# A change to a kernel

A Trainium2 kernel in Tile for eight cores. Each change is traced through the code before it is run; then its result is given, and at the end why.

## The reference

~~~python
import numpy as np
import jax
import jax.numpy as jnp
def _softmax(x, axis=-1):
    return jax.nn.softmax(x, axis=axis)
def _gelu(x):
    return jax.nn.gelu(x, approximate=True)
def _silu(x):
    return jax.nn.silu(x)
def _sigmoid(x):
    return jax.nn.sigmoid(x)
def _layernorm(x, axis=-1, eps=1e-05):
    m = jnp.mean(x, axis=axis, keepdims=True)
    v = jnp.var(x, axis=axis, keepdims=True)
    return (x - m) / jnp.sqrt(v + eps)
def _scatter_add(tgt, idx, src, axis=0):
    return tgt.at[idx].add(src)
def _segment_sum(src, seg, n):
    return jax.ops.segment_sum(src, seg, n)
kernel_name = 'mk_seq_preln_d1_jaxref_r8_db6601'
def setup_float32(seed: int=0):
    np.random.seed(seed)
    _w = jnp.asarray
    def _L0_attn_setup():
        import math
        import jax, jax.numpy as jnp
        import numpy as np
        D_MODEL = 512
        N_HEADS = 32
        N_KV_HEADS = 8
        D_HEAD = D_MODEL // N_HEADS
        GROUP = N_HEADS // N_KV_HEADS
        ROPE = dict(rope_theta=500000.0, factor=32.0, hi_freq_factor=4.0, lo_freq_factor=1.0, original_context_length=1024)
        def _rope_cos_sin(head_dim, pos, dtype):
            idx = jnp.arange(0, head_dim, 2, dtype=jnp.float32) / head_dim
            freq = 1.0 / (2.0 * math.pi) * ROPE['rope_theta'] ** (-idx)
            factor, lo, hi = (ROPE['factor'], ROPE['lo_freq_factor'], ROPE['hi_freq_factor'])
            L0 = ROPE['original_context_length']
            freq_low, freq_high = (lo / L0, hi / L0)
            freq_scaled = jnp.where(freq < freq_low, freq / factor, freq)
            smooth = jnp.clip((L0 * freq - lo) / (hi - lo), 0.0, 1.0)
            freq_smooth = (1.0 - smooth) * (freq / factor) + smooth * freq
            is_mid = (freq >= freq_low) & (freq <= freq_high)
            freq = jnp.where(is_mid, freq_smooth, freq_scaled)
            phase = 2.0 * math.pi * pos.astype(jnp.float32)[:, None] * freq[None, :]
            emb = jnp.concatenate([phase, phase], axis=-1)
            return (jnp.cos(emb).astype(dtype), jnp.sin(emb).astype(dtype))
        def _rotate_half(x):
            h = x.shape[-1] // 2
            return jnp.concatenate([-x[..., h:], x[..., :h]], axis=-1)
        key = jax.random.key(0)
        ks = jax.random.split(key, 5)
        B, T = (1, 256)
        s = 0.02
        return {'resid': jax.random.normal(ks[0], (B, T, D_MODEL), jnp.float32), 'Wq': jax.random.normal(ks[1], (D_MODEL, D_MODEL), jnp.float32) * s, 'Wk': jax.random.normal(ks[2], (D_MODEL, N_KV_HEADS * D_HEAD), jnp.float32) * s, 'Wv': jax.random.normal(ks[3], (D_MODEL, N_KV_HEADS * D_HEAD), jnp.float32) * s, 'Wo': jax.random.normal(ks[4], (D_MODEL, D_MODEL), jnp.float32) * s}
    _L0_attn_in = _L0_attn_setup()
    def _L0_ffn_setup():
        import jax, jax.numpy as jnp
        import numpy as np
        D = 512
        F = 1376
        B, S = (4, 256)
        key = jax.random.key(0)
        k_x, k_g, k_u, k_d = jax.random.split(key, 4)
        scale = 0.02
        return {'x': jax.random.normal(k_x, (B, S, D), dtype=jnp.float32), 'W_gate': jax.random.normal(k_g, (F, D), dtype=jnp.float32) * scale, 'W_up': jax.random.normal(k_u, (F, D), dtype=jnp.float32) * scale, 'W_down': jax.random.normal(k_d, (D, F), dtype=jnp.float32) * scale}
    _L0_ffn_in = _L0_ffn_setup()
    _d = {'L0_attn_resid': _L0_attn_in['resid'], 'L0_attn_Wq': _L0_attn_in['Wq'], 'L0_attn_Wk': _L0_attn_in['Wk'], 'L0_attn_Wv': _L0_attn_in['Wv'], 'L0_attn_Wo': _L0_attn_in['Wo'], 'L0_ffn_W_gate': _L0_ffn_in['W_gate'], 'L0_ffn_W_up': _L0_ffn_in['W_up'], 'L0_ffn_W_down': _L0_ffn_in['W_down']}
    _x0 = _d['L0_attn_resid']
    _d['L0_attn_resid'] = jax.random.normal(jax.random.fold_in(jax.random.key(0), 1), (4, 512, 512), dtype=_x0.dtype)
    del _x0
    return _d
def reference_float32(L0_attn_resid, L0_attn_Wq, L0_attn_Wk, L0_attn_Wv, L0_attn_Wo, L0_ffn_W_gate, L0_ffn_W_up, L0_ffn_W_down):
    def _L0_attn_ref(resid, Wq, Wk, Wv, Wo):
        import math
        import jax, jax.numpy as jnp
        import numpy as np
        D_MODEL = 512
        N_HEADS = 32
        N_KV_HEADS = 8
        D_HEAD = D_MODEL // N_HEADS
        GROUP = N_HEADS // N_KV_HEADS
        ROPE = dict(rope_theta=500000.0, factor=32.0, hi_freq_factor=4.0, lo_freq_factor=1.0, original_context_length=1024)
        def _rope_cos_sin(head_dim, pos, dtype):
            idx = jnp.arange(0, head_dim, 2, dtype=jnp.float32) / head_dim
            freq = 1.0 / (2.0 * math.pi) * ROPE['rope_theta'] ** (-idx)
            factor, lo, hi = (ROPE['factor'], ROPE['lo_freq_factor'], ROPE['hi_freq_factor'])
            L0 = ROPE['original_context_length']
            freq_low, freq_high = (lo / L0, hi / L0)
            freq_scaled = jnp.where(freq < freq_low, freq / factor, freq)
            smooth = jnp.clip((L0 * freq - lo) / (hi - lo), 0.0, 1.0)
            freq_smooth = (1.0 - smooth) * (freq / factor) + smooth * freq
            is_mid = (freq >= freq_low) & (freq <= freq_high)
            freq = jnp.where(is_mid, freq_smooth, freq_scaled)
            phase = 2.0 * math.pi * pos.astype(jnp.float32)[:, None] * freq[None, :]
            emb = jnp.concatenate([phase, phase], axis=-1)
            return (jnp.cos(emb).astype(dtype), jnp.sin(emb).astype(dtype))
        def _rotate_half(x):
            h = x.shape[-1] // 2
            return jnp.concatenate([-x[..., h:], x[..., :h]], axis=-1)
        B, T, _ = resid.shape
        q = (resid @ Wq).reshape(B, T, N_HEADS, D_HEAD).transpose(0, 2, 1, 3)
        k = (resid @ Wk).reshape(B, T, N_KV_HEADS, D_HEAD).transpose(0, 2, 1, 3)
        v = (resid @ Wv).reshape(B, T, N_KV_HEADS, D_HEAD).transpose(0, 2, 1, 3)
        cos, sin = _rope_cos_sin(D_HEAD, jnp.arange(T), resid.dtype)
        cos = cos[None, None]
        sin = sin[None, None]
        q = q * cos + _rotate_half(q) * sin
        k = k * cos + _rotate_half(k) * sin
        qg = q.reshape(B, N_KV_HEADS, GROUP, T, D_HEAD)
        att = jnp.einsum('bhgqd,bhkd->bhgqk', qg.astype(jnp.float32), k.astype(jnp.float32)) / math.sqrt(D_HEAD)
        causal = jnp.tril(jnp.ones((T, T), dtype=bool))
        att = jnp.where(causal[None, None, None], att, -jnp.inf)
        probs = jax.nn.softmax(att, axis=-1).astype(resid.dtype)
        ctx = jnp.einsum('bhgqk,bhkd->bhgqd', probs, v)
        out = ctx.reshape(B, N_HEADS, T, D_HEAD).transpose(0, 2, 1, 3).reshape(B, T, D_MODEL)
        return out @ Wo
    def _L0_ffn_ref(x, W_gate, W_up, W_down):
        import jax, jax.numpy as jnp
        import numpy as np
        D = 512
        F = 1376
        B, S = (4, 256)
        out_shape = x.shape[:-1] + (W_down.shape[0],)
        xt = x.reshape(-1, x.shape[-1])
        up = xt @ W_up.T
        gate = jax.nn.silu(xt @ W_gate.T)
        y = gate * up @ W_down.T
        return y.reshape(out_shape)
    x = L0_attn_resid
    x = x + _L0_attn_ref(_layernorm(x, axis=-1), L0_attn_Wq, L0_attn_Wk, L0_attn_Wv, L0_attn_Wo)
    x = x + _L0_ffn_ref(_layernorm(x, axis=-1), L0_ffn_W_gate, L0_ffn_W_up, L0_ffn_W_down)
    return x
_drawn_inputs = setup_float32
def setup_float32(seed=0):
    import zlib
    import numpy as np
    out = dict(_drawn_inputs(seed))
    spreads = {}
    factors = {'L0_attn_Wq': 8.0, 'L0_attn_Wk': 8.0}
    for name, (base, spread) in spreads.items():
        noise = np.random.default_rng([zlib.crc32(name.encode()), seed]).standard_normal(out[name].shape)
        drawn = base * np.exp(spread * noise) if base else spread * noise
        out[name] = jnp.asarray(drawn.astype(out[name].dtype))
    for name, factor in factors.items():
        out[name] = (out[name] * factor).astype(out[name].dtype)
    return out
def setup_inputs():
    return {k: jnp.asarray(v).astype(jnp.bfloat16) for k, v in setup_float32(0).items()}
def reference(**inputs):
    out = reference_float32(**{k: v.astype(jnp.float32) for k, v in inputs.items()})
    return jax.tree.map(lambda v: v.astype(jnp.bfloat16), out)
~~~

## The kernel

This version passes the check below. Parts that the changes do not touch are left out, as marked.

~~~python
import math
import ml_dtypes
import numpy as np
import concourse.bass as bass
from concourse import mybir
ACT = mybir.ActivationFunctionType
ALU = mybir.AluOpType
AX = mybir.AxisListType
BF = mybir.dt.bfloat16
F32 = mybir.dt.float32
NEG = -1.0e30
GROUPS = [list(range(8))]
FT = [128] * 10 + [96]
T_COS, T_SIN, T_CQ, T_MN = 0, 256, 512, 768
T_W = 896
C_ID, C_S, C_RM, C_K1, C_COS, C_SIN = 0, 128, 640, 644, 645, 1157
C_A, C_W = 645, 1669
# ... lines 18 to 25 left out
def _rope_tables(pos):
    theta, factor, hi, lo, l0 = 500000.0, 32.0, 4.0, 1.0, 1024
    f32 = np.float32
    idx = np.arange(0, 16, 2, dtype=f32) / f32(16)
    freq = (f32(1.0 / (2.0 * math.pi)) * np.power(f32(theta), -idx)).astype(f32)
    scaled = np.where(freq < f32(lo / l0), freq / f32(factor), freq)
    smooth = np.clip((f32(l0) * freq - f32(lo)) / f32(hi - lo), 0.0, 1.0).astype(f32)
    fsm = (1.0 - smooth) * (freq / f32(factor)) + smooth * freq
    mid = (freq >= f32(lo / l0)) & (freq <= f32(hi / l0))
# ... lines 35 to 40 left out
def _tables():
    t = np.zeros((2, 128, T_W), np.float32)
    for h in range(2):
        i = np.arange(256)
        pos = 128 * (i // 64) + 64 * h + i % 64
        cos, sin = _rope_tables(pos)
        t[h, :, T_COS : T_COS + 256] = np.tile(cos.T, (8, 1))
        t[h, :, T_SIN : T_SIN + 256] = np.tile(sin.T, (8, 1))
        t[h, 16::32, T_CQ : T_CQ + 256] = -4.0 * _shift(pos)
        p, q = np.arange(128)[:, None], np.arange(128)[None, :] % 64
        t[h, :, T_MN : T_MN + 128] = np.where(p <= 64 * h + q, 3.0e38, 0.0)
    c = np.zeros((128, C_W), np.float32)
    c[:, C_ID : C_ID + 128] = np.eye(128)
    rot = np.zeros((128, 128), np.float32)
    for g in range(8):
        for d in range(8):
            rot[16 * g + d + 8, 16 * g + d] = -1.0
            rot[16 * g + d, 16 * g + d + 8] = 1.0
    for s in range(2):
        sel = np.zeros((128, 128), np.float32)
        for g in range(s, 8, 2):
            for d in range(16):
                sel[16 * g + d, 32 * (g // 2) + d] = 1.0
        c[:, C_S + 256 * s : C_S + 256 * s + 128] = sel
        c[:, C_S + 256 * s + 128 : C_S + 256 * s + 256] = rot @ sel
    for gi in range(4):
        c[32 * gi : 32 * gi + 32, C_RM + gi] = 1.0
    c[16::32, C_K1] = 1.0
    cos, sin = _rope_tables(np.arange(512))
    c[:, C_COS : C_COS + 512] = np.tile(cos.T, (8, 1))
    c[:, C_SIN : C_SIN + 512] = np.tile(sin.T, (8, 1))
    return t.astype(ml_dtypes.bfloat16), c.astype(ml_dtypes.bfloat16)
def kernel(tc, ins, outs):
    nc = tc.nc
    x = ins["L0_attn_resid"]
    wq, wk, wv, wo = (ins["L0_attn_W" + n] for n in "qkvo")
    wg, wu, wd = (ins["L0_ffn_W_" + n] for n in ("gate", "up", "down"))
    out = outs[0]
    tab_np, con_np = _tables()
    tab_d = nc.inline_tensor(tab_np, name="rope_and_masks")
    con_d = nc.inline_tensor(con_np, name="constants")
    hq = nc.tensor.snap(64 * (nc.tensor.partition_id() % 2))
    with (
        tc.sbuf_pool(name="sb", bufs=1) as sb,
        tc.sbuf_pool(name="wk2", bufs=2) as w2,
        tc.sbuf_pool(name="wk4", bufs=4) as w4,
        tc.psum_pool(name="psc", bufs=1) as psc,
        tc.psum_pool(name="ps2", bufs=2) as ps2,
        tc.psum_pool(name="psm", bufs=3) as psm,
    ):
        xt = sb.tile([128, 4, 512], BF, name="xt")
        con = sb.tile([128, C_W], BF, name="con")
        wq_s = sb.tile([128, 4, 512], BF, name="wq_s")
        wk_s = sb.tile([128, 4, 128], BF, name="wk_s")
        wv_s = sb.tile([128, 4, 128], BF, name="wv_s")
        wo_s = sb.tile([128, 4, 512], BF, name="wo_s")
        wgn = sb.tile([128, 2, 2, 512], BF, name="wgn")
        wdn = sb.tile([64, 1376], BF, name="wdn")
        tab = sb.tile([128, T_W], BF, name="tab")
        xo = sb.tile([128, 2, 512], BF, name="xo")
        nhalf = sb.tile([128, 4], F32, name="nhalf")
        nc.gpsimd.memset(nhalf[:], -0.5)
        warm = sb.tile([128, 512], BF, name="warm")
        nc.vector.memset(warm[:], 0.0)
        nc.sync.dma_start(out=xt[:, 0, :], in_=x[0, 0:128, :])
        nc.scalar.dma_start(out=xt[:, 1, :], in_=x[0, 128:256, :])
        nc.sync.dma_start(out=con[:, 0:C_A], in_=con_d[:, 0:C_A])
        nc.scalar.dma_start(out=wq_s[:], in_=wq.rearrange("(p k) n -> p k n", p=128))
        nc.sync.dma_start(out=wk_s[:], in_=wk.rearrange("(p k) n -> p k n", p=128))
        nc.scalar.dma_start(out=con[:, C_A:], in_=con_d[:, C_A:])
        nc.sync.dma_start(out=xt[:, 2:4, :], in_=x[0, 256:512, :].rearrange("(j p) d -> p j d", p=128))
        nc.scalar.dma_start(out=wgn[:, 0, 0, :], in_=wg[0:128, :])
        nc.scalar.dma_start(out=wgn[0:44, 0, 1, :], in_=wg[128:172, :])
        h = nc.sync.snap(nc.sync.partition_id() % 2)
        nc.sync.dma_start(out=tab[:], in_=tab_d[bass.ds(h, 1)].rearrange("o p w -> (o p) w"))
        nc.sync.dma_start(out=wgn[:, 1, 0, :], in_=wu[0:128, :])
        nc.sync.dma_start(out=wgn[0:44, 1, 1, :], in_=wu[128:172, :])
        nc.sync.dma_start(out=wv_s[:], in_=wv.rearrange("(p k) n -> p k n", p=128))
        nc.sync.dma_start(out=wdn[:], in_=wd[:, :])
        for jj in range(2):
            nc.sync.dma_start(
                out=xo[64 * jj : 64 * jj + 64, :, :],
                in_=x.rearrange("o (t jj two p) d -> two jj p (o t) d", two=2, p=64, jj=2)[bass.ds(h, 1), jj].rearrange(
                    "o p t d -> (o p) t d"
                ),
            )
        nc.sync.dma_start(out=wo_s[:], in_=wo.rearrange("(k p) n -> p k n", p=128))
        ident = con[:, C_ID : C_ID + 128]
        pw = psm.tile([128, 512], F32, name="mm")
        for i in range(9):
            nc.tensor.matmul(pw[:], lhsT=warm[:, 0:128], rhs=warm[:], start=i == 0, stop=i == 8)
        vaug = sb.tile([128, 4, 8, 17], BF, name="vaug")
        nc.gpsimd.memset(vaug[:], 1.0)
        mine = sb.tile([128, 2080], BF, name="mine")
        nc.gpsimd.memset(mine[96:128, 2016:2080], 0.0)
        wall = sb.tile([128, 8, 2080], BF, name="wall")
        left = sb.tile([128, 2, 4, 8, 44], BF, name="left")
        pd = []
        for i in range(3):
            t_ = sb.tile([128, 4, 256], BF, name=f"pd{i}")
# ... lines 141 to 289 stand in the diff
                cc.wait_inc(cc.sems[0], inc, acquire=[wall[:]])
            for w in range(2):
                nc.gpsimd.tensor_copy(
                    out=left[:, w],
                    in_=wall[:, :, 688 * w : 688 * w + 688].rearrange("p r (k f) -> p k r f", k=4)[:, :, :, 128:172],
# ... lines 295 to 348 stand in the diff
                out=ctxn[:, t, :].rearrange("p (gi s e) -> p gi s e", gi=4, s=2)[:, :, s, :].rearrange(
                    "p gi (hh d) -> p gi hh d", hh=4
                ),
                in0=cx[:, :, 0:16].rearrange("p (gi hh) d -> p gi hh d", gi=4),
# ... lines 353 to 359 stand in the diff
            ctxT = w2.tile([128, 4, 128], BF, name="ctxT")
            pt = psm.tile([128, 4, 128], BF, name="mm")
            for k in range(4):
                nc.tensor.transpose(pt[:, k, :], ctxn[:, t, 128 * k : 128 * k + 128], ident)
            nc.vector.tensor_copy(out=ctxT[:], in_=pt[:])
            po = psm.tile([128, 512], F32, name="mm")
            for k in range(4):
                nc.tensor.matmul(po[:], lhsT=ctxT[:, k, :], rhs=wo_s[:, k, :], start=k == 0, stop=k == 3)
            yield
# ... lines 369 to 375 stand in the diff
                nc.tensor.transpose(pt[:, k, :], x2[:, 128 * k : 128 * k + 128], ident)
            nc.vector.tensor_copy(out=x2T[:], in_=pt[:])
            yield
            hT = w2.tile([128, 11, 128], BF, name="hT")
            for i0, i1 in ((0, 2), (2, 4), (4, 6), (6, 8), (8, 10), (10, 11)):
                m, n = FT[i0], i1 - i0
                pgu = psm.tile([128, 2, 2, 128], F32, name="mm")
                for w in range(2):
                    for i in range(i0, i1):
                        for k in range(4):
                            if i < 8:
                                lt = wall[:, i, 688 * w + 172 * k : 688 * w + 172 * k + 128]
                            else:
                                lt = left[:, w, k].rearrange("p r f -> p (r f)")[:, 128 * (i - 8) : 128 * (i - 8) + FT[i]]
                            nc.tensor.matmul(
                                pgu[0:m, w, i - i0, :], lhsT=lt, rhs=x2T[:, k, :], start=k == 0, stop=k == 3
                            )
                th = w2.tile([128, 2, 128], BF, name="th")
                ga = w2.tile([128, 2, 128], BF, name="ga")
                nc.scalar.activation(out=th[0:m, 0:n], in_=pgu[0:m, 0, 0:n], func=ACT.Tanh, scale=0.5)
                nc.vector.scalar_tensor_tensor(
                    out=ga[0:m, 0:n], in0=th[0:m, 0:n], scalar=1.0, in1=pgu[0:m, 0, 0:n], op0=ALU.add, op1=ALU.mult
                )
                nc.vector.tensor_tensor(out=hT[0:m, i0:i1, :], in0=ga[0:m, 0:n], in1=pgu[0:m, 1, 0:n], op=ALU.mult)
                yield
            yield
            py = psm.tile([128, 512], F32, name="mm")
            for i in range(11):
                m = FT[i]
                nc.tensor.matmul(
                    py[:],
                    lhsT=hT[0:m, i, :],
                    rhs=wall[0:m, :, 1376 + 64 * i : 1376 + 64 * i + 64],
                    start=i == 0,
                    stop=i == 10,
                )
            nc.vector.tensor_tensor(out=y[:, t, :], in0=py[:], in1=x1[:], op=ALU.add)
            with tc.collective(replica_groups=GROUPS, shared_outs=[recv[:, t]], sems=1) as cc:
                inc = cc.remote_dma_broadcast_einops(
# ... lines 415 to 440 stand in the diff
~~~

## The check

Each version is built for the chip and then run in the instruction-level simulator with its race detector on. The run must end, and the outputs must be finite and agree with the reference within bounds. A version can fail by a data race, a semaphore race, a deadlock, NaN or inf, wrong values, a read of memory that it has not written, or a refusal by the build. The simulator fills memory that was never written with NaN and refuses most reads of bytes that still belong to an earlier tile. Tile gives a tile its slot at its first write; tiles of one tag take their slots in the order in which the code first writes them, while other ready work may be reordered; a deadlock over slots is found when the kernel is built. The race detector takes semaphore waits and drains, with what follows from them, as order. Queue order serves between TensorE's matmuls and transposes, except in the row-tile case below; on another engine it does not order a compute instruction's write after an earlier compute instruction's read, whatever the distance. It also counts as data races, when nothing orders them, two engines on one PSUM bank and 32-partition quadrant, reads included; two matmuls from different row tiles of one tiling mode into one bank and quadrant; and two Pool instructions in which different Q7 cores both read or both write the same 16 partitions, the cores being counted from each operand's start partition. A wait on an engine's compute instruction covers its earlier compute instructions. Most reads of SBUF or PSUM bytes last written under another tensor's name are refused, padding included.

## Change 1, to the kernel above

~~~diff
--- before.py
+++ after.py
@@ -141,149 +141,161 @@
             nc.vector.memset(t_[:, :, 0:64], 0.0)
             pd.append(t_)
         rmask = sb.tile([128, 5], F32, name="rmask")
-        def layernorm(srcs, dsts):
-            n = len(srcs)
-            st = w4.tile([128, 2, 6], F32, name="st")
-            mv = w4.tile([128, 2, 2], F32, name="mv")
-            rs = w4.tile([128, 2], F32, name="rs")
-            for i in range(n):
-                nc.vector.bn_stats(out=st[:, i, :], in_=srcs[i])
-                nc.vector.bn_aggr(out=mv[:, i, :], in_=st[:, i, :])
-            nc.vector.tensor_scalar(
-                out=rs[:, 0:n], in0=mv[:, 0:n, 1], scalar1=1e-5, scalar2=None, op0=ALU.add
-            )
-            nc.gpsimd.tensor_tensor(out=rs[:, 0:n], in0=rs[:, 0:n], in1=nhalf[:, 0:n], op=ALU.pow)
-            for i in range(n):
+        class Norm:
+            def __init__(self, srcs, dsts):
+                self.srcs, self.dsts, self.n = srcs, dsts, len(srcs)
+                self.st = w4.tile([128, 2, 6], F32, name="st")
+                self.mv = w4.tile([128, 2, 2], F32, name="mv")
+                self.rs = w4.tile([128, 2], F32, name="rs")
+            def stats(self, i):
+                nc.vector.bn_stats(out=self.st[:, i, :], in_=self.srcs[i])
+                nc.vector.bn_aggr(out=self.mv[:, i, :], in_=self.st[:, i, :])
+            def power(self):
+                n = self.n
                 nc.vector.tensor_scalar(
-                    out=dsts[i], in0=srcs[i], scalar1=mv[:, i, 0:1], scalar2=rs[:, i : i + 1], op0=ALU.subtract, op1=ALU.mult
-                )
+                    out=self.rs[:, 0:n], in0=self.mv[:, 0:n, 1], scalar1=1e-5, scalar2=None, op0=ALU.add
+                )
+                nc.gpsimd.tensor_tensor(out=self.rs[:, 0:n], in0=self.rs[:, 0:n], in1=nhalf[:, 0:n], op=ALU.pow)
+            def apply(self):
+                for i in range(self.n):
+                    nc.vector.tensor_scalar(
+                        out=self.dsts[i],
+                        in0=self.srcs[i],
+                        scalar1=self.mv[:, i, 0:1],
+                        scalar2=self.rs[:, i : i + 1],
+                        op0=ALU.subtract,
+                        op1=ALU.mult,
+                    )
         xT = sb.tile([128, 4, 4, 128], BF, name="xT")
         qa = sb.tile([128, 2, 2, 4, 128], BF, name="qa")
         kz = sb.tile([128, 4, 2, 512], BF, name="kz")
         wq_v = sb.tile([128, 4, 4, 128], BF, name="wq_v")
-        def prologue(t):
-            xn = w2.tile([128, 2, 512], BF, name="xn")
-            layernorm([xt[:, 2 * t, :], xt[:, 2 * t + 1, :]], [xn[:, 0, :], xn[:, 1, :]])
-            if t == 0:
-                for k in range(4):
-                    (nc.gpsimd.tensor_copy if k % 2 else nc.scalar.copy)(
-                        out=wq_v[:, k].rearrange("p hh (g e) -> p hh g e", g=8),
-                        in_=wq_s[:, k, :].rearrange("p (g hh e) -> p hh g e", g=8, hh=4),
-                    )
-            for i in range(2):
+        class Half:
+            def __init__(self, t):
+                self.t = t
+                self.xn = w2.tile([128, 2, 512], BF, name="xn")
+                self.ln = Norm([xt[:, 2 * t, :], xt[:, 2 * t + 1, :]], [self.xn[:, 0, :], self.xn[:, 1, :]])
+            def transpose(self, i, copy):
                 pt = psm.tile([128, 4, 128], BF, name="mm")
                 for k in range(4):
-                    nc.tensor.transpose(pt[:, k, :], xn[:, i, :].rearrange("p (c k) -> p k c", k=4)[:, k], ident)
-                if i:
-                    nc.vector.tensor_copy(out=xT[:, :, 2 * t + i, :], in_=pt[:])
-                else:
-                    nc.scalar.copy(out=xT[:, :, 2 * t + i, :], in_=pt[:])
-            if t == 0:
-                nc.vector.tensor_copy(out=rmask[:], in_=con[:, C_RM : C_RM + 5])
-            pk = psm.tile([128, 256], F32, name="mm")
-            for k in range(4):
-                nc.tensor.matmul(
-                    pk[:],
-                    lhsT=wk_s[:, k, :],
-                    rhs=xT[:, k, 2 * t : 2 * t + 2, :].rearrange("p j q -> p (j q)"),
-                    start=k == 0,
-                    stop=k == 3,
-                )
-            ab = w2.tile([128, 2, 256], BF, name="abk")
-            for r, o in ((0, C_COS), (1, C_SIN)):
-                nc.vector.tensor_tensor(
-                    out=ab[:, r], in0=pk[:], in1=con[:, o + 256 * t : o + 256 * t + 256], op=ALU.mult
-                )
-            pq = psm.tile([128, 4, 128], F32, name="mm")
-            for hh in range(4):
+                    nc.tensor.transpose(pt[:, k, :], self.xn[:, i, :].rearrange("p (c k) -> p k c", k=4)[:, k], ident)
+                copy(out=xT[:, :, 2 * self.t + i, :], in_=pt[:])
+            def kproj(self):
+                self.pk = psm.tile([128, 256], F32, name="mm")
                 for k in range(4):
                     nc.tensor.matmul(
-                        pq[:, hh, :],
-                        lhsT=wq_v[:, k, hh],
-                        rhs=xT[:, k, 2 * t : 2 * t + 2, bass.ds(hq, 64)],
+                        self.pk[:],
+                        lhsT=wk_s[:, k, :],
+                        rhs=xT[:, k, 2 * self.t : 2 * self.t + 2, :].rearrange("p j q -> p (j q)"),
                         start=k == 0,
                         stop=k == 3,
                     )
-            pp = psm.tile([128, 2, 256], F32, name="mm")
-            for s in range(2):
-                for r in range(2):
-                    o = C_S + 256 * s + 128 * r
-                    nc.tensor.matmul(pp[:, s, :], lhsT=con[:, o : o + 128], rhs=ab[:, r], start=r == 0, stop=r == 1)
-            kp = w2.tile([128, 2, 256], BF, name="kp")
-            nc.scalar.activation(out=kp[:], in_=pp[:], func=ACT.Identity, bias=rmask[:, 4:5], scale=1.0)
-            qab = w2.tile([128, 2, 4, 128], BF, name="abq")
-            if t == 0:
-                qraw = sb.tile([128, 4, 128], BF, name="qraw")
-                nc.scalar.copy(out=qraw[:], in_=pq[:])
-            else:
-                qraw = pq
-            for r, o in ((0, T_COS), (1, T_SIN)):
-                nc.vector.tensor_tensor(
-                    out=qab[:, r],
-                    in0=qraw[:],
-                    in1=tab[:, o + 128 * t : o + 128 * t + 128].unsqueeze(1).broadcast_to([128, 4, 128]),
-                    op=ALU.mult,
-                )
-            for gi in range(4):
+            def kab(self):
+                self.ab = w2.tile([128, 2, 256], BF, name="abk")
+                for r, o in ((0, C_COS + 256 * self.t), (1, C_SIN + 256 * self.t)):
+                    nc.vector.tensor_tensor(out=self.ab[:, r], in0=self.pk[:], in1=con[:, o : o + 256], op=ALU.mult)
+            def selk(self):
+                pp = psm.tile([128, 2, 256], F32, name="mm")
+                for s in range(2):
+                    for r in range(2):
+                        o = C_S + 256 * s + 128 * r
+                        nc.tensor.matmul(
+                            pp[:, s, :], lhsT=con[:, o : o + 128], rhs=self.ab[:, r], start=r == 0, stop=r == 1
+                        )
+                self.kp = w2.tile([128, 2, 256], BF, name="kp")
+                nc.scalar.activation(out=self.kp[:], in_=pp[:], func=ACT.Identity, bias=rmask[:, 4:5], scale=1.0)
+            def kzs(self, gi):
                 nc.vector.tensor_scalar(
-                    out=kz[:, gi, :, 256 * t : 256 * t + 256],
-                    in0=kp[:],
+                    out=kz[:, gi, :, 256 * self.t : 256 * self.t + 256],
+                    in0=self.kp[:],
                     scalar1=rmask[:, gi : gi + 1],
                     scalar2=None,
                     op0=ALU.mult,
                 )
-            for s in range(2):
-                ps = psm.tile([128, 4, 128], F32, name="mm")
-                for r in range(2):
-                    o = C_S + 256 * s + 128 * r
-                    nc.tensor.matmul(
-                        ps.rearrange("p a q -> p (a q)"),
-                        lhsT=con[:, o : o + 128],
-                        rhs=qab[:, r].rearrange("p a q -> p (a q)"),
-                        start=r == 0,
-                        stop=r == 1,
+            def qproj(self, copied):
+                self.pq = psm.tile([128, 4, 128], F32, name="mm")
+                for hh in range(4):
+                    for k in range(4):
+                        nc.tensor.matmul(
+                            self.pq[:, hh, :],
+                            lhsT=wq_v[:, k, hh],
+                            rhs=xT[:, k, 2 * self.t : 2 * self.t + 2, bass.ds(hq, 64)],
+                            start=k == 0,
+                            stop=k == 3,
+                        )
+                if copied:
+                    qraw = sb.tile([128, 4, 128], BF, name="qraw")
+                    nc.scalar.copy(out=qraw[:], in_=self.pq[:])
+                    self.pq = qraw
+            def qab_(self):
+                self.qab = w2.tile([128, 2, 4, 128], BF, name="abq")
+                for r, o in ((0, T_COS + 128 * self.t), (1, T_SIN + 128 * self.t)):
+                    nc.vector.tensor_tensor(
+                        out=self.qab[:, r],
+                        in0=self.pq[:],
+                        in1=tab[:, o : o + 128].unsqueeze(1).broadcast_to([128, 4, 128]),
+                        op=ALU.mult,
                     )
+            def selq(self):
+                self.ps = []
+                for s in range(2):
+                    ps = psm.tile([128, 4, 128], F32, name="mm")
+                    for r in range(2):
+                        o = C_S + 256 * s + 128 * r
+                        nc.tensor.matmul(
+                            ps.rearrange("p a q -> p (a q)"),
+                            lhsT=con[:, o : o + 128],
+                            rhs=self.qab[:, r].rearrange("p a q -> p (a q)"),
+                            start=r == 0,
+                            stop=r == 1,
+                        )
+                    self.ps.append(ps)
+            def qas(self, s):
+                o = T_CQ + 128 * self.t
                 nc.vector.tensor_tensor(
-                    out=qa[:, t, s],
-                    in0=ps[:],
-                    in1=tab[:, T_CQ + 128 * t : T_CQ + 128 * t + 128].unsqueeze(1).broadcast_to([128, 4, 128]),
+                    out=qa[:, self.t, s],
+                    in0=self.ps[s][:],
+                    in1=tab[:, o : o + 128].unsqueeze(1).broadcast_to([128, 4, 128]),
                     op=ALU.add,
                 )
-            pv = psm.tile([128, 2, 128], F32, name="mm")
-            for i in range(2):
-                for k in range(4):
-                    nc.tensor.matmul(
-                        pv[:, i, :], lhsT=xT[:, k, 2 * t + i, :], rhs=wv_s[:, k, :], start=k == 0, stop=k == 3
-                    )
-            nc.scalar.copy(
-                out=vaug[:, 2 * t : 2 * t + 2].rearrange("p j g e -> p (j g) e")[:, :, 0:16],
-                in_=pv.rearrange("p j (g d) -> p (j g) d", g=8),
+            def vproj(self):
+                t = self.t
+                pv = psm.tile([128, 2, 128], F32, name="mm")
+                for i in range(2):
+                    for k in range(4):
+                        nc.tensor.matmul(
+                            pv[:, i, :], lhsT=xT[:, k, 2 * t + i, :], rhs=wv_s[:, k, :], start=k == 0, stop=k == 3
+                        )
+                nc.scalar.copy(
+                    out=vaug[:, 2 * t : 2 * t + 2].rearrange("p j g e -> p (j g) e")[:, :, 0:16],
+                    in_=pv.rearrange("p j (g d) -> p (j g) d", g=8),
+                )
+        def weights_gu(i, copy):
+            dst = mine[:, 688 * i : 688 * i + 688].rearrange("p (k f) -> p k f", k=4)
+            pa = psm.tile([128, 4, 128], BF, name="mm")
+            for k in range(4):
+                nc.tensor.transpose(pa[:, k, :], wgn[:, i, 0, 128 * k : 128 * k + 128], ident)
+            copy(out=dst[:, :, 0:128], in_=pa[:])
+            pb = psm.tile([128, 4, 44], BF, name="mm")
+            for k in range(4):
+                nc.tensor.transpose(pb[:, k, :], wgn[0:44, i, 1, 128 * k : 128 * k + 128], ident[0:44, 0:44])
+            copy(out=dst[:, :, 128:172], in_=pb[:])
+        dstd = mine[:, 1376:2080].rearrange("p (i d) -> p i d", i=11)
+        wdv = wdn.rearrange("p (r f) -> p r f", r=8)
+        stg = sb.tile([64, 352], BF, name="stg")
+        def weights_dn(lo, hi):
+            pa = psm.tile([128, 8, 64], BF, name="mm")
+            for i in range(lo, hi):
+                src = wdv[:, i, 0:128] if i < 8 else stg[:, 128 * (i - 8) : min(128 * (i - 7), 352)]
+                nc.tensor.transpose(pa[0 : FT[i], i - lo, :], src, ident[0:64, 0:64])
+            full = min(hi, 10)
+            nc.vector.tensor_scalar(
+                out=dstd[:, lo:full, :], in0=pa[:, 0 : full - lo], scalar1=0.5, scalar2=None, op0=ALU.mult
             )
-        def weights():
-            for i in range(2):
-                dst = mine[:, 688 * i : 688 * i + 688].rearrange("p (k f) -> p k f", k=4)
-                pa = psm.tile([128, 4, 128], BF, name="mm")
-                for k in range(4):
-                    nc.tensor.transpose(pa[:, k, :], wgn[:, i, 0, 128 * k : 128 * k + 128], ident)
-                nc.scalar.copy(out=dst[:, :, 0:128], in_=pa[:])
-                pb = psm.tile([128, 4, 44], BF, name="mm")
-                for k in range(4):
-                    nc.tensor.transpose(pb[:, k, :], wgn[0:44, i, 1, 128 * k : 128 * k + 128], ident[0:44, 0:44])
-                nc.scalar.copy(out=dst[:, :, 128:172], in_=pb[:])
-            dstd = mine[:, 1376:2080].rearrange("p (i d) -> p i d", i=11)
-            wdv = wdn.rearrange("p (r f) -> p r f", r=8)
-            stg = sb.tile([64, 352], BF, name="stg")
-            nc.gpsimd.tensor_copy(out=stg.rearrange("p (r f) -> p r f", r=8), in_=wdv[:, :, 128:172])
-            for lo, hi in ((0, 8), (8, 11)):
-                pa = psm.tile([128, 8, 64], BF, name="mm")
-                for i in range(lo, hi):
-                    src = wdv[:, i, 0:128] if i < 8 else stg[:, 128 * (i - 8) : min(128 * (i - 7), 352)]
-                    nc.tensor.transpose(pa[0 : FT[i], i - lo, :], src, ident[0:64, 0:64])
-                if lo == 0:
-                    nc.scalar.mul(out=dstd[:, 0:8, :], in_=pa[:], mul=0.5)
-                else:
-                    nc.scalar.mul(out=dstd[:, 8:10, :], in_=pa[:, 0:2], mul=0.5)
-                    nc.scalar.mul(out=dstd[0:96, 10, :], in_=pa[0:96, 2], mul=0.5)
+            if hi == 11:
+                nc.vector.tensor_scalar(
+                    out=dstd[0:96, 10, :], in0=pa[0:96, 10 - lo], scalar1=0.5, scalar2=None, op0=ALU.mult
+                )
         def gather():
             with tc.collective(replica_groups=GROUPS, shared_outs=[wall[:]], sems=1) as cc:
                 inc = cc.remote_dma_broadcast_einops(wall[:], mine[:], remote_sem=cc.sems[0], repeat="R p f -> S p R f")
@@ -295,54 +307,23 @@
                 )
         ctxn = sb.tile([128, 2, 512], BF, name="ctxn")
         state = {"pd": 0}
-        def exp_pass(t, s):
-            cx = psc.tile([128, 16, 17], F32, name="cx")
-            for gi in range(4):
-                g = 2 * gi + s
-                ptiles = []
-                if t:
-                    sc = ps2.tile([128, 1024], F32, name="sc")
-                    for kb in range(2):
-                        nc.tensor.matmul(
-                            sc[:, 512 * kb : 512 * kb + 512],
-                            lhsT=kz[:, gi, s, 128 * kb : 128 * kb + 128],
-                            rhs=qa[:, t, s].rearrange("p a q -> p (a q)"),
-                            start=True,
-                            stop=True,
-                        )
-                    p = w4.tile([128, 2, 4, 128], BF, name="p")
-                    nc.scalar.activation(out=p.rearrange("p k h q -> p (k h q)"), in_=sc[:], func=ACT.Exp, scale=0.25)
-                    ptiles += [p[:, 0], p[:, 1]]
-                k0 = kz[:, gi, s, 256 * t : 256 * t + 128]
-                k1 = kz[:, gi, s, 256 * t + 128 : 256 * t + 256]
-                sd = ps2.tile([128, 3, 256], F32, name="sc")
-                for i, (kk, q0) in enumerate(((k1, 64), (k0, 0), (k0, 64))):
-                    nc.tensor.matmul(sd[:, i], lhsT=kk, rhs=qa[:, t, s, :, q0 : q0 + 64], start=True, stop=True)
-                pt = pd[state["pd"] % 3]
-                state["pd"] += 1
-                nc.scalar.activation(
-                    out=pt[:, :, 64:256].rearrange("p h (b q) -> p b h q", b=3),
-                    in_=sd.rearrange("p b (h q) -> p b h q", h=4),
-                    func=ACT.Exp,
-                    scale=0.25,
-                )
-                nc.vector.tensor_tensor(
-                    out=pt[:, :, 64:192],
-                    in0=pt[:, :, 64:192],
-                    in1=tab[:, T_MN : T_MN + 128].unsqueeze(1).broadcast_to([128, 4, 128]),
-                    op=ALU.min,
-                )
-                ptiles += [pt[:, :, 128:256], pt[:, :, 0:128]]
-                for hh in range(4):
-                    for kb, p in enumerate(ptiles):
-                        nc.tensor.matmul(
-                            cx[:, 4 * gi + hh, :],
-                            lhsT=p[:, hh, :],
-                            rhs=vaug[:, kb, g, :],
-                            start=kb == 0,
-                            stop=kb == len(ptiles) - 1,
-                        )
-                yield
+        state.update(cx=None, pend=None)
+        def context(t, s, gi, ptiles):
+            g = 2 * gi + s
+            if gi == 0:
+                state["cx"] = psc.tile([128, 16, 17], F32, name="cx")
+            cx = state["cx"]
+            for hh in range(4):
+                for kb, p in enumerate(ptiles):
+                    nc.tensor.matmul(
+                        cx[:, 4 * gi + hh, :],
+                        lhsT=p[:, hh, :],
+                        rhs=vaug[:, kb, g, :],
+                        start=kb == 0,
+                        stop=kb == len(ptiles) - 1,
+                    )
+            if gi < 3:
+                return
             rc = w2.tile([128, 16], F32, name="rc")
             nc.vector.reciprocal(out=rc[:], in_=cx[:, :, 16])
             nc.vector.tensor_tensor(
@@ -353,7 +334,47 @@
                 in1=rc.rearrange("p (gi hh) -> p gi hh", gi=4).unsqueeze(3).broadcast_to([128, 4, 4, 16]),
                 op=ALU.mult,
             )
-            yield
+        def flush():
+            if state["pend"]:
+                context(*state["pend"])
+                state["pend"] = None
+        def step(t, s, gi):
+            ptiles = []
+            if t:
+                sc = ps2.tile([128, 1024], F32, name="sc")
+                for kb in range(2):
+                    nc.tensor.matmul(
+                        sc[:, 512 * kb : 512 * kb + 512],
+                        lhsT=kz[:, gi, s, 128 * kb : 128 * kb + 128],
+                        rhs=qa[:, t, s].rearrange("p a q -> p (a q)"),
+                        start=True,
+                        stop=True,
+                    )
+                p = w4.tile([128, 2, 4, 128], BF, name="p")
+                nc.scalar.activation(out=p.rearrange("p k h q -> p (k h q)"), in_=sc[:], func=ACT.Exp, scale=0.25)
+                ptiles += [p[:, 0], p[:, 1]]
+            k0 = kz[:, gi, s, 256 * t : 256 * t + 128]
+            k1 = kz[:, gi, s, 256 * t + 128 : 256 * t + 256]
+            sd = ps2.tile([128, 3, 256], F32, name="sc")
+            for i, (kk, q0) in enumerate(((k1, 64), (k0, 0), (k0, 64))):
+                nc.tensor.matmul(sd[:, i], lhsT=kk, rhs=qa[:, t, s, :, q0 : q0 + 64], start=True, stop=True)
+            pt = pd[state["pd"] % 3]
+            state["pd"] += 1
+            nc.scalar.activation(
+                out=pt[:, :, 64:256].rearrange("p h (b q) -> p b h q", b=3),
+                in_=sd.rearrange("p b (h q) -> p b h q", h=4),
+                func=ACT.Exp,
+                scale=0.25,
+            )
+            flush()
+            nc.vector.tensor_tensor(
+                out=pt[:, :, 64:192],
+                in0=pt[:, :, 64:192],
+                in1=tab[:, T_MN : T_MN + 128].unsqueeze(1).broadcast_to([128, 4, 128]),
+                op=ALU.min,
+            )
+            ptiles += [pt[:, :, 128:256], pt[:, :, 0:128]]
+            state["pend"] = (t, s, gi, ptiles)
         y = sb.tile([128, 2, 512], BF, name="y")
         recv = sb.tile([128, 2, 8, 512], BF, name="recv")
         def tail(t):
@@ -369,7 +390,10 @@
             x1 = w2.tile([128, 512], F32, name="x1")
             nc.vector.tensor_tensor(out=x1[:], in0=po[:], in1=xo[:, t, :], op=ALU.add)
             x2 = w2.tile([128, 512], BF, name="x2")
-            layernorm([x1[:]], [x2[:]])
+            ln = Norm([x1[:]], [x2[:]])
+            ln.stats(0)
+            ln.power()
+            ln.apply()
             x2T = w2.tile([128, 4, 128], BF, name="x2T")
             pt = psm.tile([128, 4, 128], BF, name="mm")
             for k in range(4):
@@ -415,26 +439,84 @@
                     recv[:, t], y[:, t, :], remote_sem=cc.sems[0], repeat="R p f -> S p R f"
                 )
                 cc.wait_inc(cc.sems[0], inc, acquire=[recv[:, t]])
-            ov = out.rearrange("b (t jj h p) d -> t jj p b h d", t=2, jj=2, h=2)
+            ov = out.rearrange("b (t jj h p) d -> t jj h p b d", t=2, jj=2, h=2)
             for jj in range(2):
-                for b in range(4):
+                for hh in range(2):
                     (nc.sync if jj else nc.scalar).dma_start(
-                        out=ov[t, jj, :, b], in_=recv[64 * jj : 64 * jj + 64, t, 2 * b : 2 * b + 2, :]
+                        out=ov[t, jj, hh],
+                        in_=recv[64 * jj : 64 * jj + 64, t].rearrange("p (b h) d -> h p b d", h=2)[hh],
                     )
-        def run(*gens):
-            gens = list(gens)
-            while gens:
-                for gen in list(gens):
-                    if next(gen, gens) is gens:
-                        gens.remove(gen)
-        prologue(0)
-        weights()
+        E = mybir.EngineType
+        pcopy = nc.gpsimd.tensor_copy
+        h0, h1 = Half(0), Half(1)
+        with tc.manual_schedule(engines={E.PE, E.DVE, E.Activation, E.Pool}):
+            nc.vector.tensor_copy(out=rmask[:], in_=con[:, C_RM : C_RM + 5])
+            h0.ln.stats(0)
+            h0.ln.stats(1)
+            h0.ln.power()
+            h0.ln.apply()
+            for k in range(4):
+                (pcopy if k % 2 else nc.scalar.copy)(
+                    out=wq_v[:, k].rearrange("p hh (g e) -> p hh g e", g=8),
+                    in_=wq_s[:, k, :].rearrange("p (g hh e) -> p hh g e", g=8, hh=4),
+                )
+            h0.transpose(0, nc.scalar.copy)
+            h0.transpose(1, nc.vector.tensor_copy)
+            h0.kproj()
+            h0.qproj(True)
+            h0.kab()
+            h1.ln.stats(0)
+            h0.selk()
+            h0.qab_()
+            h0.selq()
+            h1.ln.stats(1)
+            h1.ln.power()
+            h0.kzs(0)
+            h0.qas(0)
+            step(0, 0, 0)
+            h0.kzs(1)
+            h0.kzs(2)
+            h0.kzs(3)
+            step(0, 0, 1)
+            h0.vproj()
+            h0.qas(1)
+            h1.ln.apply()
+            weights_gu(0, nc.vector.tensor_copy)
+            step(0, 0, 2)
+            h1.transpose(0, nc.vector.tensor_copy)
+            weights_gu(1, nc.vector.tensor_copy)
+            step(0, 0, 3)
+            h1.transpose(1, nc.vector.tensor_copy)
+            pcopy(out=stg.rearrange("p (r f) -> p r f", r=8), in_=wdv[:, :, 128:172])
+            weights_dn(0, 8)
+            weights_dn(8, 11)
+            step(0, 1, 0)
+            h1.kproj()
+            h1.qproj(False)
+            step(0, 1, 1)
+            h1.kab()
+            h1.selk()
+            h1.qab_()
+            h1.vproj()
+            step(0, 1, 2)
+            h1.kzs(0)
+            h1.selq()
+            h1.qas(0)
+            step(0, 1, 3)
+            h1.kzs(1)
+            h1.qas(1)
+            h1.kzs(2)
+            h1.kzs(3)
         gather()
-        run(exp_pass(0, 0))
-        prologue(1)
-        run(exp_pass(0, 1))
-        def second():
-            yield from exp_pass(1, 0)
-            yield from exp_pass(1, 1)
-        run(second(), tail(0))
-        run(tail(1))
+        def drive(gen, n):
+            for _ in range(n):
+                next(gen, None)
+        t0, t1 = tail(0), tail(1)
+        for i in range(8):
+            step(1, i // 4, i % 4)
+            if i >= 2:
+                drive(t0, 1)
+        flush()
+        drive(t1, 1)
+        drive(t0, 99)
+        drive(t1, 99)
~~~

### Trace

1. The diff, hunk by hunk.
   - `layernorm` becomes class `Norm` (tags `st`, `mv`, `rs` in `w4`, 4 slots).
   - `prologue` becomes class `Half`, split into methods: PSUM tag `mm` (3 slots), `abk`, `kp`, `abq`, `qraw`, `xT`, `kz`, `qa`, `vaug`.
   - `weights` becomes `weights_gu` and `weights_dn`, with copies on VectorE and `stg` filled by Pool.
   - `exp_pass` becomes `step`, `context` and `flush`. The context matmuls of one step are issued in the next through `state["pend"]`; `cx` (1 slot), `sc` (2 slots), `pd` (3 tiles).
   - `tail` calls `Norm` piecewise.
   - The output DMAs are regrouped: `ov[t, jj, hh]`, four per t.
   - The driver becomes a hand order under `tc.manual_schedule` for PE, DVE, Activation and Pool, then `gather()` and a loop over `step(1, ...)` with `drive`.

2. `Norm`: do the statistics precede their use? For `h0`, `stats(0)`, `stats(1)`, `power()`, `apply()` follow one another. For `h1`, `stats(0)` and `stats(1)` come before `power()`, and `apply()` stands before both `h1.transpose` calls. Each of the three tags has 4 slots against three norms in all (`h0`, `h1`, two tails make four, with short lives). Tile slots go at first write, so creating `Half(1)` early costs nothing. This closes.

3. Can tag `mm` deadlock in the fixed order? Numbering the tiles: `pw` 0, two transposes 1 and 2, `pk` 3, `pq` 4, `pp` 5, `ps` 6 and 7, `pv` 8, gate 9 and 10, `h1.transpose(0)` 11, up 12 and 13, `h1.transpose(1)` 14, down 15 and 16, `pk` 17, `pq` 18, `pp` 19, `pv` 20, `ps` 21 and 22.
   - Tile 6 reuses tile 3, whose reader `kab` is earlier on VectorE. Tile 7 reuses 4, which `nc.scalar.copy(out=qraw...)` has read.
   - Tile 8 reuses 5, read by the `kp` activation. Tile 9 reuses 6, read by `qas(0)`. Tile 10 reuses 7, read by `qas(1)`, which stands before `weights_gu(0, ...)`.
   - Tile 20 reuses 17 (`kab`), 21 reuses 18 (`qab_`), 22 reuses 19 (`kp`). Every reader is issued before the next writer, so no cycle forms.

4. PSUM space: `cx` is 16·17·4 = 1088 bytes, one bank; `sc` is 4096 bytes, two banks, times 2; `mm` three banks. The total is 8 banks, which the Trainium skill's PSUM page gives as the number per partition. The `cx` handover: a new `cx` arises at `gi == 0`, flushed in `step(0, 1, 1)`; the previous one is read by `reciprocal` and the multiply in `step(0, 1, 0)`. VectorE has that work earlier, so the single slot is released.

5. `pd` rotation: `step` n writes `pd[n % 3]`, and its context runs in step n+1. Step n+3 rewrites the tile after that context was issued, and Tile adds the wait on the matmul. Columns 0:64 remain zero from the memset. `flush()` stands between the exponential and `ALU.min`, and touches only the earlier tile. This closes.

6. `kz` and `qa` before use: `step(0, 0, 0)` reads `kz[:, 0]` and `qa[:, 0, 0]`, after `kzs(0)` and `qas(0)`. `step(0, 0, 1)` follows `kzs(1..3)`. `step(0, 1, 0)` follows `qas(1)`. For t = 1, all four `kzs` and both `qas` precede the loop.

7. `vaug` before use: who writes V before the first context reads it? The writers are `nc.gpsimd.memset(vaug[:], 1.0)` and, for blocks 0 and 1, the copy in `h0.vproj()` to `[:, :, 0:16]`.
   - `step(0, 0, 0)`: `flush()` finds `pend=None`; the step ends with `state["pend"] = (0, 0, 0, ptiles)`.
   - `kzs(1)`, `kzs(2)`, `kzs(3)`.
   - `step(0, 0, 1)`: scores, exponential, then `flush()` runs `context(0, 0, 0, ptiles)`. Its matmuls take `rhs=vaug[:, kb, g, :]` with g = 0 and kb = 0, 1.
   - Only then comes `h0.vproj()`.
   
   Is there a line that writes V before that? None is printed between the memset and this point, and the old code had the whole `prologue(0)`, its `pv` copy included, before `exp_pass(0, 0)`. Tile derives dependencies from the traced order, so the later copy becomes a write after a read and must wait for these matmuls.

8. What does the read give? All 17 columns of block kb, group 0 are 1.0. The bytes were written under `vaug`, so this is no unwritten read, and Tile orders memset, matmul and copy, so no race. Every column of `cx[:, 0:4, :]` then equals the sum of the probabilities, and after `reciprocal` and the multiply, `ctxn` for t = 0, `gi` 0, s 0 is about 1.0 in 4·16 = 64 of the 512 columns.

9. Is the error large enough? The true values are averages of V, whose entries have spread near 0.02·√512 ≈ 0.45 about zero. A mistake of about 1 in 64 columns, through `wo_s` with entries of spread 0.02, adds about 0.02·√64 ≈ 0.16 per output element, with larger extremes, on an output whose residual has spread 1. It hits every row with t = 0. That is far above bfloat16 rounding; the bounds' exact size is not given.

10. Later groups: `context(0, 0, 1)` is flushed in `step(0, 0, 2)`, after `h0.vproj()`. For t = 1, `h1.vproj()` precedes every `step(1, ...)`. Only group 0 of t = 0 is affected.

11. Remaining places.
   - `weights_dn(8, 11)`: `full` = 10, so `pa[:, 0:2]` holds two full 128-row transposes and `pa[0:96, 2]` the last. `stg` is written by Pool before. Pool copies touch only SBUF, and VectorE writes bf16 to SBUF, so the operands are legal.
   - The output: `rearrange("p (b h) d -> h p b d", h=2)[hh]` picks slots 2b + hh, as `ov[t, jj, hh]` does in rows; shapes [64, 4, 512] agree.
   - `drive(t0, 1)` starts at i = 2; `context(0, 1, 3)` was flushed at i = 0, so `ctxn[:, 0]` is complete. `flush()` precedes `drive(t1, 1)`.
   - `po` of `t1` is held while `t0` finishes, but its reader `x1` depends on nothing of `t0`'s rest, and outside the manual block ready work may move.

12. Weighing: the slot orders close, and no race or uninitialised read appears. The fault of step 7 is fixed by the written order and so occurs on every schedule: finite, wrong attention values for one KV group in half the rows. The forecast is wrong values.

Verdict before the run: it gives wrong values (chance of passing: 4 in 100).

### Result

The version gave wrong values.

~~~text
AssertionError: relative error 1.234066e-01 > 2e-2
assert 0.12340662085787857 < 0.02
~~~

## Trying a fix

Trace step 7 found this fault; the message's relative error 1.234066e-01 against 2e-2 fits the size estimated in step 9. A repair must write V blocks 0 and 1 before the first `flush()` with work, so `h0.vproj()` moves ahead of `step(0, 0, 1)`.

~~~diff
--- before.py
+++ after.py
@@ -478,6 +478,6 @@
             h0.kzs(2)
             h0.kzs(3)
+            h0.vproj()
             step(0, 0, 1)
-            h0.vproj()
             h0.qas(1)
             h1.ln.apply()
~~~

The `vaug` copy now precedes every context matmul, so group 0 reads V. `step` takes no `mm` tile, so `pv` stays tile 8 and reuses tile 5, whose reader, the `kp` activation, is earlier; no PSUM is added. On ScalarE the copy goes before the second exponential and waits only for matmuls that precede that step. The remaining risk is a second, smaller value error hidden under the first; the other contexts read written blocks, so this weighs little. Chance of passing: 94 in 100.

The patched version passed the check.

The pass confirms that V written before the first deferred context suffices, and the patch cures the fault; the patched version was not run on a chip. It gives up placing the V projection's matmuls and copy behind the scores and exponential of `step(0, 0, 1)`. The line could also stand before `step(0, 0, 0)`. "waits only for matmuls" is false: the copy also waits for Pool's `nc.gpsimd.memset(vaug[:], 1.0)`.

## Why change 1 failed

The deciding rule is the code's own order: dependencies are taken from the order in which accesses are traced, so a producer written after its reader becomes a write after a read, and waits instead of supplying the data. Before the change, all of `prologue(0)`, its copy of `pv` into `vaug` included, stood ahead of `exp_pass(0, 0)`. A chip would be harmed too (not run): the program itself orders the read before the write.

The trace in hindsight. Steps 7 and 8 decided it, and they hold.

Step 2 has one false count: "three norms in all". Two halves and two tails make four, as its own parenthesis then says; four slots hold them.

Step 9 left the bounds open. Its 0.16 per element falls in half the rows, so over all rows it comes to about 0.16/√2 ≈ 0.11 against a residual of spread 1, which fits the size reported. The run reached the value comparison, which bears out steps 3 and 4 on slots: no deadlock came first. Step 11's remark on `po` leans on freedom to reorder, and the build got past it. The patched version passed with that part unchanged.

To carry over. When a change moves a producer or a consumer, find the first read of each buffer in the new order and check that its real writer, not just an initialising memset, is traced earlier. A memset of ones makes a missing write finite and race-free, so only the value comparison shows it.
